# A change to a kernel

A Trainium2 kernel in raw Bass. Each change is traced through the code before it is run; then its result is given, and at the end why.

## The inputs

From the reference program:

~~~python
kernel_name = 'mk_lm_tower_d1_tok_ids2048_r4_351864'
~~~

The reference program's inputs, by name, type and shape:

~~~text
x: int32 [1, 2048]
L0_tok_emb_table: float32 [128, 512]
L0_tok_norm_weight: float32 [512]
L0_tok_proj_weight: float32 [512, 512]
L0_attn_Wq: float32 [16, 512, 32]
L0_attn_bq: float32 [16, 32]
L0_attn_Wk: float32 [16, 512, 32]
L0_attn_bk: float32 [16, 32]
L0_attn_Wv: float32 [16, 512, 32]
L0_attn_bv: float32 [16, 32]
L0_attn_Wo: float32 [512, 512]
L0_attn_bo: float32 [512]
L0_ffn_gate_w: float32 [512, 8]
L0_ffn_up_w: float32 [512, 2048]
L0_ffn_down_w: float32 [2048, 512]
L0_ffn_expert_weight: float32 [512, 512]
L0_ffn_ln_gamma: float32 [512]
L0_ffn_ln_beta: float32 [512]
~~~

## The kernel

This version passes the check below. Parts that the changes do not touch are left out, as marked.

~~~python
import concourse.bass as bass
from concourse import mybir
from contextlib import ExitStack
F32 = mybir.dt.float32
F16 = mybir.dt.float16
I32 = mybir.dt.int32
ALU = mybir.AluOpType
ACT = mybir.ActivationFunctionType
AX = mybir.AxisListType
ABSMAX = bass.bass_isa.ReduceOp.absmax
P = 128
SEQ = 2048
DM = 512
KC = DM // P
HEADS = 16
HD = DM // HEADS
INTER = 2048
IC = INTER // P
NEXP = 8
GT = 512
GROUPS = SEQ // GT
# ... lines 22 to 27 stand in the diff
XSHIFT = 11
RSHIFT = 17
# ... lines 30 to 32 left out
EPS_LN = 1e-5
def tower(nc, ids_col, emb, norm_w, proj_t, wq, wk, wv, bq, bk, bv, wo, bo, up, down, expert, gate, gamma, beta, out):
    ctx = ExitStack()
    with ctx:
        def sb(name, shape, dt):
            return ctx.enter_context(nc.sbuf_tensor(name, shape, dt))
        def sem(name):
            return ctx.enter_context(nc.semaphore(name))
        wo_hl = sb("wo_hl", [P, 2, KC, DM], F16)
        up_hl = sb("up_hl", [P, 2, KC, INTER], F16)
        ex_hl = sb("ex_hl", [P, 2, KC, DM], F16)
        dn_hl = sb("dn_hl", [P, 2, IC, DM], F16)
        gt_hl = sb("gt_hl", [P, 2, KC, NEXP], F16)
        sc_hl = sb("sc_hl", [P, 2, HEADS, P], F16)
        tk_hl = sb("tk_hl", [P, 2, DM], F16)
# ... lines 48 to 55 stand in the diff
        tokr = rawu[:, 0:1024].rearrange("p (b n) -> p b n", b=2)
        xrow = rawu[:, 1024:2048].rearrange("p (b n) -> p b n", b=2)
        h1 = rawu[:, 2048:4096].rearrange("p (j n) -> p j n", j=TILES)
        h1b = rawu[:, 4096:6144].rearrange("p (j n) -> p j n", j=TILES)
        xt_hl = rawu[:, 6144:8192].bitcast(F16).rearrange("p (a k t) -> p a k t", a=2, k=KC)
# ... lines 61 to 64 left out
        fin = rawd[:, 4096:5120].rearrange("p (b n) -> p b n", b=2)
        sq_hl = rawd[:, 5120:5120 + RING * DM].bitcast(F16).rearrange("p (b a n) -> p b a n", b=RING, a=2)
        gam = rawd[:, 5120 + RING * DM:5120 + RING * DM + DM]
        bet = rawd[:, 5120 + RING * DM + DM:5120 + RING * DM + 2 * DM]
        raww = yt_hl[:, :, :, :].rearrange("p a k n -> p (a k n)").bitcast(F32).rearrange("p (k n) -> p k n", k=KC)
        rawe = probT[:, 1]
        wflat = dn_hl[:, :, :, :].rearrange("p a k n -> p (a k n)").bitcast(F32).rearrange("p (w k n) -> p w k n", w=4, k=KC)
        pj_sb, wq_sb, wk_sb, wv_sb = (wflat[:, i] for i in range(4))
# ... lines 73 to 84 stand in the diff
        bv_sb = sflat[:, DM:2 * DM]
        qT = sflat[:, 2 * DM:3 * DM].rearrange("p (k v) -> p k v", k=KC)
# ... lines 87 to 89 left out
        ident = sb("ident", [P, P], F32)
# ... lines 91 to 97 left out
        rawg = sb("rawg", [P, KC, NEXP], F32)
        mxs = sb("mxs", [P, 4], F32)
        ssq = sb("ssq", [P, 4], F32)
        ams = sb("ams", [P, 4], F32)
        mx = sb("mx", [P, 8], F32)
        am = sb("am", [P, 8], F32)
        p2 = sb("p2", [P, 8], F32)
        inv = sb("inv", [P, 8], F32)
        scl = sb("scl", [P, 8], F32)
        kap = sb("kap", [P, 4], F32)
# ... lines 108 to 117 stand in the diff
        rsx = sb("rsx", [P, TILES], F32)
        bny = sb("bny", [P, TILES, 6], F32)
        mvy = sb("mvy", [P, TILES, 2], F32)
        vey = sb("vey", [P, TILES], F32)
        rsy = sb("rsy", [P, TILES], F32)
        top8 = sb("top8", [P, TILES, 8], F32)
        rout = sb("rout", [P, TILES], F32)
        nbias = sb("nbias", [P, TILES], F32)
        SC, TK, VL, WO, EX, GA, UP, DN = range(8)
        KO, KE, KY = range(3)
# ... lines 128 to 140 stand in the diff
            "s_whi", "s_wlo", "s_uphi", "s_uplo", "s_dnhi", "s_dnlo"))
        s_scored, s_added, s_max, s_exp, s_rec, s_norm, s_trn, s_pt = (sem(n) for n in (
            "s_scored", "s_added", "s_max", "s_exp", "s_rec", "s_norm", "s_trn", "s_pt"))
        s_pv, s_yh, s_yl = sem("s_pv"), sem("s_yh"), sem("s_yl")
        s_tg, s_wo, s_tokr, s_h1, s_bn, s_agg, s_ve, s_rs, s_x, s_xt, s_xh, s_xl, s_h1b = (sem(n) for n in (
# ... lines 146 to 153 stand in the diff
                return
            eng.wait_ge(s, value)
# ... lines 156 to 159 left out
        def _(sp):
            for b in range(2):
                sp.sem_inc(s_out[b], 16)
            def load(dst, src, name):
                sp.dma_start(dst, src).then_inc(ld[name], 16)
# ... lines 165 to 170 left out
            load(bqk[:, 1], bk, "bqk")
            load(wk_sb, wk.rearrange("(k p) n -> p k n", p=P), "wk")
# ... lines 173 to 179 stand in the diff
            load(rawd[:, :].rearrange("p (k n) -> p k n", k=IC), down.rearrange("(k p) n -> p k n", p=P), "dn")
            sp.wait_ge(s_dnlo, 4)
            load(gam, gamma.partition_broadcast(P), "gam")
            load(bet, beta.partition_broadcast(P), "gam")
            def store(g):
                for j in range(TILES):
                    sp.wait_ge(s_fin, g * TILES + j + 1)
                    sp.dma_start(out[bass.ds(g * GT + j * P, P), :], fin[:, j % 2]).then_inc(s_out[j % 2], 16)
            with sp.Fori(0, GROUPS) as g:
                store(g)
            for b in range(2):
                sp.wait_ge(s_out[b], 16 * (GROUPS * TILES // 2 + 1))
        @block.gpsimd
# ... lines 193 to 204 stand in the diff
            nc.gpsimd.affine_select(out=tri[:, :], in_=ones[:, :], compare_op=ALU.is_ge, fill=0.0, base=0,
                                    pattern=[[1, P]], channel_multiplier=-1).then_inc(s_pool0, 1)
            def rsqrt(dst, src, n):
                return nc.gpsimd.tensor_tensor(dst, src, half[:, 0:n], ALU.pow)
            def all_largest(dst, src, n):
                pool.wait_ge(s_mx, n)
                nc.gpsimd.partition_all_reduce(dst, src, P, ABSMAX).then_inc(s_am, 1)
            for i in range(3):
                pool.wait_ge(s_var0, i + 1)
# ... lines 214 to 225 stand in the diff
            pool.wait_ge(s_ams, 1)
            nc.gpsimd.tensor_tensor(ams[:, 0:2], ams[:, 0:2], ams[:, 2:4], ALU.add).then_inc(s_ams, 1)
# ... lines 228 to 237 stand in the diff
                                        rawd[:, k * 2048:(k + 1) * 2048].rearrange("p (k n) -> p k n", k=4),
                                        dn_hl[:, 0, 4 * k:4 * k + 4], ALU.subtract).then_inc(s_dnlo, 1)
            def row_norms(g):
                for j in range(TILES):
                    pool.wait_ge(s_ve, g * TILES + j + 1)
                    rsqrt(rsx[:, j:j + 1], vex[:, j:j + 1], 1).then_inc(s_rs, 1)
            def row_plus_beta(j, g):
                nc.gpsimd.tensor_tensor(h1b[:, j], h1[:, j], bet, ALU.add).then_inc(s_h1b, 1)
            def finish(j, g):
                pool.wait_ge(s_zn, g * TILES + j + 1)
                nc.gpsimd.tensor_tensor(y[:, j], y[:, j], gam, ALU.mult).then_inc(s_zg, 1)
                pool.wait_ge(s_zg, g * TILES + j + 1)
                pool.wait_ge(s_out[j % 2], g * (8 * TILES) + (j // 2 + 1) * 16)
                nc.gpsimd.tensor_tensor(fin[:, j % 2], y[:, j], h1b[:, j], ALU.add).then_inc(s_fin, 1)
            row_norms(0)
            pool.wait_ge(ld["gam"], 32)
            pool.wait_ge(s_h1, TILES)
            for j in range(TILES):
                row_plus_beta(j, 0)
            with pool.Fori(0, GROUPS - 1) as g:
# ... lines 258 to 271 stand in the diff
                if scale is None:
                    return nc.scalar.copy(dst, src)
                return nc.scalar.activation(dst, src, ACT.Copy, scale=scale)
            act.wait_ge(s_rowT, 1)
            copy(colT, psS[:, :]).then_inc(s_colT, 1)
            act.wait_ge(s_proj, 1)
            copy(tok[:, :], psT[:, :]).then_inc(s_psb, 1)
            def ln_counts(b, src):
                dst = lnc[:, 4 * b:4 * b + 4, :].rearrange("p j v -> p (j v)")
                act.wait_ge(s_cnt, b + 1)
                nc.scalar.activation(dst, src[:, :], ACT.Ln, bias=lnb[:, 0:1]).then_inc(s_lnraw, 1)
                act.wait_ge(s_lnraw, b + 1)
                need(act, s_lnc, b)
                nc.scalar.activation(unseen, dst, ACT.Relu, bias=lnb[:, 1:2], scale=-UNSEEN).then_inc(s_unseen, 1)
            ln_counts(0, bank[0])
            ln_counts(1, bank[1])
            for b in range(2):
                act.wait_ge(s_ohT, b + 1)
# ... lines 290 to 301 stand in the diff
                     bank[j][:, :].rearrange("p (c v) -> p c v", v=P), scl[:, SC:SC + 1]).then_inc(s_hi, 1)
            copy(tk_hl[:, 0], tok[:, :], scl[:, TK:TK + 1]).then_inc(s_hi, 1)
            ln_counts(2, psS)
            ln_counts(3, psT)
            def output_high():
                act.wait_ge(s_scl, 3)
                copy(wo_hl[:, 0], raww, scl[:, WO:WO + 1]).then_inc(s_whi, 1)
            def expert_high():
                act.wait_ge(s_lnc, 4)
                copy(ex_hl[:, 0], rawe, scl[:, EX:EX + 1]).then_inc(s_whi, 1)
                copy(gt_hl[:, 0], rawg[:, :, :], scl[:, GA:GA + 1]).then_inc(s_whi, 1)
            def down_squares(k):
                act.wait_ge(ld["dn"], 16)
                nc.scalar.activation(dn_hl[:, 1, 4 * k:4 * k + 4].rearrange("p k n -> p (k n)"),
                                     rawd[:, k * 2048:(k + 1) * 2048], ACT.Square,
# ... lines 317 to 327 stand in the diff
                ps = psT if bank_of is None else bank_of
                act.wait_ge(s_trn, g * UNITS + u + 1)
                if q >= 2 and j == 0:
                    act.wait_ge(s_pv, g * HQ + q - 1)
                copy(probT[:, q % 2, :, j * P:(j + 1) * P],
                     ps[:, :].rearrange("p (h t) -> p h t", h=4)).then_inc(s_pt, 1)
# ... lines 334 to 344 stand in the diff
                     psU[b][:, :].rearrange("p (k t) -> p k t", k=KC)).then_inc(s_xh, 1)
            def square(i, g):
                act.wait_ge(s_up, g * IC + i + 1)
                nc.scalar.activation(relu[:, i % 2], psU[i % 2][:, :], ACT.Relu,
                                     scale=2.0 ** -(XSHIFT + RSHIFT)).then_inc(s_relu, 1)
                act.wait_ge(s_relu, g * IC + i + 1)
                if i >= 2:
                    act.wait_ge(s_sl, g * IC + i - 1)
# ... lines 353 to 384 stand in the diff
            act.wait_ge(s_dnlo, 4)
# ... lines 386 to 396 stand in the diff
                    token_rows(j, g + 1)
                split_x(0, g + 1, 1)
# ... lines 399 to 401 left out
                split_x(3, g + 1, 0)
                for j in range(TILES):
# ... lines 404 to 411 stand in the diff
            def link(ins):
                chain[0] += 1
                ins.then_inc(s_dve, 1)
                dve.wait_ge(s_dve, chain[0])
            def largest(col, src, ax):
                return nc.vector.tensor_reduce(mx[:, col:col + 1], src, ax, ALU.max, apply_absolute_value=True)
# ... lines 418 to 421 left out
            def scales(a, b, n):
                dve.wait_ge(s_am, n)
                link(nc.vector.tensor_scalar(p2[:, a:b], am[:, a:b], 2.0 ** -100, 2.0 ** 100, ALU.max, ALU.min))
                link(nc.vector.tensor_scalar(p2[:, a:b].bitcast(I32), p2[:, a:b].bitcast(I32), 0x7F800000, None,
                                             ALU.bitwise_and))
                link(nc.vector.tensor_scalar(inv[:, a:b], p2[:, a:b], 2.0 ** -TOP, None, ALU.mult))
                link(nc.vector.tensor_scalar(scl[:, a:b].bitcast(I32), p2[:, a:b].bitcast(I32), 0x7F800000, None,
                                             ALU.bitwise_xor))
                link(nc.vector.tensor_scalar(scl[:, a:b], scl[:, a:b], 2.0 ** (TOP - 1), None, ALU.mult))
                nc.vector.tensor_scalar(p2[:, a:b], scl[:, a:b], 1.0, None, ALU.mult).then_inc(s_scl, 1)
# ... lines 432 to 462 left out
            dve.wait_ge(ld["bo"], 16)
# ... lines 464 to 466 left out
            def counts_done(b):
                lb = lnc[:, 4 * b:4 * b + 4, :].rearrange("p j v -> p (j v)")
                dve.wait_ge(s_unseen, b + 1)
# ... lines 470 to 475 stand in the diff
                last = nc.vector.tensor_scalar(qT[:, m], psU[0][:, m * P:(m + 1) * P], bqk[:, 0, m:m + 1], float(HD) ** -0.5,
                                               ALU.add, ALU.mult)
            last.then_inc(s_qk, 1)
            dve.wait_ge(s_qkv, 2)
# ... lines 480 to 497 stand in the diff
                low(sc_hl[:, 1].rearrange("p (c j) v -> p c j v", j=4)[:, :, j, :],
                    bank[j][:, :].rearrange("p (c v) -> p c v", v=P),
                    sc_hl[:, 0].rearrange("p (c j) v -> p c j v", j=4)[:, :, j, :], SC, s_hi, s_lo, j + 1)
# ... lines 501 to 514 stand in the diff
                link(nc.vector.tensor_scalar(kap[:, KO:KO + 1], inv[:, VL:VL + 1], inv[:, WO:WO + 1], None, ALU.mult))
                link(nc.vector.tensor_scalar(kap[:, KE:KE + 1], inv[:, GA:GA + 1], inv[:, EX:EX + 1],
# ... lines 517 to 520 left out
            def down_high(k):
                raw = rawd[:, k * 2048:(k + 1) * 2048].rearrange("p (k n) -> p k n", k=4)
                nc.vector.tensor_scalar(dn_hl[:, 0, 4 * k:4 * k + 4], raw, scl[:, DN:DN + 1], None, ALU.mult)
                nc.vector.tensor_scalar(raw, raw, scl[:, DN:DN + 1], None, ALU.mult).then_inc(s_dnhi, 1)
            def carry_wait():
                nc.vector.tensor_copy(carrier[:, :], half[:, 0:1])
# ... lines 527 to 553 stand in the diff
                dve.wait_ge(s_bn, g * TILES + j + 1)
                carry_wait()
                nc.vector.bn_aggr(mvx[:, j], bnx[:, j]).then_inc(s_agg, 1)
                dve.wait_ge(s_agg, g * TILES + j + 1)
                nc.vector.tensor_scalar(vex[:, j:j + 1], mvx[:, j, 1:2], EPS_LN, 2.0 ** (-2 * XSHIFT), ALU.add,
                                        ALU.mult).then_inc(s_ve, 1)
# ... lines 560 to 581 left out
            def low_square(i, g):
# ... lines 583 to 638 stand in the diff
            low_x(2, 0, 1)
            low_x(3, 0, 0)
            with dve.Fori(0, GROUPS - 1) as g:
                routing(g)
                for i in range(IC):
# ... lines 644 to 677 stand in the diff
            def split_product(dst, stat_hl, mov_hl, n, steps, start=True, stop=True):
                for k in range(steps):
                    for a, b in ((0, 0), (0, 1), (1, 0)):
                        last = mm(dst, stat_hl(a, k), mov_hl(b, k), start=start and k == 0 and a == b,
                                  stop=stop and k == steps - 1 and a == 1)
                return last
# ... lines 684 to 690 left out
            def token_columns(n):
                pe.wait_ge(s_row, n + 1)
# ... lines 693 to 699 stand in the diff
            for k in range(KC):
                last = mm(psT[:, :], colT[:, k], pj_sb[:, k], start=k == 0, stop=k == KC - 1)
# ... lines 702 to 734 left out
            def score(u, g, ps=psS, banks=1):
                q, j = u // TILES, u % TILES
                need(pe, s_added, g * UNITS + u + 1 - banks)
                if u == 0:
                    need(pe, s_tokr, g * TILES)
                t = bass.ds(g * GT + j * P, P)
                for a in range(2):
                    last = mm(ps[:, :], oht[:, t], sc_hl[:, a, 4 * q:4 * q + 4, :].rearrange("p h v -> p (h v)"),
                              start=a == 0, stop=a == 1)
                last.then_inc(s_scored, 1)
            def transpose_probs(u, g, alone=False):
                ps = psU[u % 2] if alone else psT
                pe.wait_ge(s_norm, g * UNITS + u + 1)
                if alone:
                    need(pe, s_pt, u - 1)
                else:
                    need(pe, s_pt, g * UNITS + u)
                    if u % TILES == 0 and u > 0:
                        pe.wait_ge(s_yl, g * HQ + u // TILES)
# ... lines 754 to 760 stand in the diff
                if alone:
                    need(pe, s_yl, q)
                for h in range(4):
                    c = (4 * q + h) * HD
# ... lines 765 to 772 stand in the diff
                    pe.wait_ge(s_tokr, g * TILES + j)
# ... lines 774 to 783 stand in the diff
                if bank_free is not None:
# ... lines 785 to 797 left out
            def up_chunk(i, g):
# ... lines 799 to 801 left out
                split_product(psU[i % 2][:, :], lambda a, k: up_hl[:, a, k, c], lambda b, k: xt_hl[:, b, k, :], GT,
                              KC).then_inc(s_up, 1)
            def down_tile(j, i, g):
                c = slice(j * P, (j + 1) * P)
                return split_product(psY[j][:, :], lambda a, k: sq_hl[:, i % RING, a, c],
                                     lambda b, k: dn_hl[:, b, i], DM, 1, start=i == 0, stop=i == IC - 1)
            def down_chunk(i, g):
                pe.wait_ge(s_sl, g * IC + i + 1)
# ... lines 810 to 840 stand in the diff
            pe.wait_ge(s_uplo, KC)
            pe.wait_ge(s_dnlo, 4)
            with pe.Fori(0, GROUPS - 1) as g:
# ... lines 844 to 857 stand in the diff
                attend(HQ - 1, g + 1)
# ... lines 859 to 875 stand in the diff
                up_chunk(i, GROUPS - 1)
                if i == 0:
# ... lines 878 to 886 stand in the diff
    import numpy as np
# ... lines 888 to 911 left out
~~~

## The check

Each version is built for the chip and then run in the instruction-level simulator with its race detector on. The run must end, and the outputs must be finite and agree with the reference within bounds. A version can fail by a data race, a semaphore race, a deadlock, NaN or inf, wrong values, a read of memory that it has not written, or a refusal by the build. The simulator fills memory that was never written with NaN and refuses most reads of bytes that still belong to an earlier tile.

## Change 1, to the kernel above

~~~diff
--- before.py
+++ after.py
@@ -22,6 +22,7 @@
 TILES = GT // P
 HQ = HEADS // 4
 UNITS = HQ * TILES
+UBUF = 4
 RING = 3
 EXPERT_BANK = (0, 1, 0, 0)
 TOP = 14
@@ -48,8 +49,7 @@
         oht = sb("oht", [P, SEQ], F16)
         lnc = sb("lnc", [P, SEQ // P, P], F32)
         val = sb("val", [P, DM], F32)
-        tadd = sb("tadd", [P, 2, 4, P], F32)
-        prob = sb("prob", [P, 2, 4, P], F32)
+        prob = sb("prob", [P, UBUF, 4, P], F32)
         probT = sb("probT", [P, 2, 4, GT], F32)
         yt_hl = sb("yt_hl", [P, 2, HQ, GT], F16)
         rawu = sb("rawu", [P, KC * INTER], F32)
@@ -73,12 +73,11 @@
         exf = ex_hl[:, :, :, :].rearrange("p a k n -> p (a k n)")
         ohr = exf[:, 0:2048].rearrange("p (j v) -> p j v", v=P)
         unseen = exf[:, 2048:3072].bitcast(F32)
-        tflat = tadd[:, :, :, :].rearrange("p b j v -> p (b j v)")
         pflat = prob[:, :, :, :].rearrange("p b j v -> p (b j v)")
-        row = tflat[:, 0:DM]
-        nrm = tflat[:, DM:2 * DM]
-        colT = pflat[:, 0:DM].rearrange("p (k v) -> p k v", k=KC)
-        kT = pflat[:, DM:2 * DM].rearrange("p (k v) -> p k v", k=KC)
+        row = pflat[:, 0:DM]
+        nrm = pflat[:, DM:2 * DM]
+        colT = pflat[:, 2 * DM:3 * DM].rearrange("p (k v) -> p k v", k=KC)
+        kT = pflat[:, 3 * DM:4 * DM].rearrange("p (k v) -> p k v", k=KC)
         tok = sb("tok", [P, DM], F32)
         sflat = sc_hl[:, :, :, :].rearrange("p a h v -> p (a h v)").bitcast(F32)
         bo_sb = sflat[:, 0:DM]
@@ -108,10 +107,14 @@
         stat = sb("stat", [P, 2, 8], F32)
         bn0 = sb("bn0", [P, 6], F32)
         carrier = sb("carrier", [P, 1], F32)
+        root = sb("root", [P, 4], F32)
+        ssw = sb("ssw", [P, 2], F32)
+        amw = sb("amw", [P, 2], F32)
+        nmean = sb("nmean", [P, TILES], F32)
         half = sb("half", [P, TILES], F32)
-        nmax = sb("nmax", [P, 2, 4], F32)
-        rsum = sb("rsum", [P, 2, 4], F32)
-        rinv = sb("rinv", [P, 2, 4], F32)
+        nmax = sb("nmax", [P, UBUF, 4], F32)
+        rsum = sb("rsum", [P, UBUF, 4], F32)
+        rinv = sb("rinv", [P, UBUF, 4], F32)
         bnx = sb("bnx", [P, TILES, 6], F32)
         mvx = sb("mvx", [P, TILES, 2], F32)
         vex = sb("vex", [P, TILES], F32)
@@ -128,13 +131,13 @@
         bank = [ctx.enter_context(nc.psum_tensor(f"bank{i}", [P, 512], F32)) for i in range(8)]
         psY, psU, psS, psT = bank[0:4], bank[4:6], bank[6], bank[7]
         ld = {n: sem("ld_" + n) for n in ("idc", "emb", "nw", "proj", "wq", "wk", "wv", "bqk", "bv", "bo",
-                                          "wo", "up", "gate", "ex", "dn", "gam")}
+                                          "wo", "up0", "up1", "up2", "up3", "gate", "ex", "dn", "gam")}
         s_iota, s_pool0, s_dve, s_act = sem("s_iota"), sem("s_pool0"), sem("s_dve"), sem("s_act")
         s_ohr, s_cnt, s_lnraw, s_unseen, s_lnc = (sem(n) for n in ("s_ohr", "s_cnt", "s_lnraw", "s_unseen", "s_lnc"))
         s_var0, s_rs0, s_row, s_rowT, s_colT, s_proj, s_psb = (sem(n) for n in (
             "s_var0", "s_rs0", "s_row", "s_rowT", "s_colT", "s_proj", "s_psb"))
         s_qkv, s_qk, s_tab, s_ohT, s_oht = sem("s_qkv"), sem("s_qk"), sem("s_tab"), sem("s_ohT"), sem("s_oht")
-        s_vsum, s_ssq, s_ams = sem("s_vsum"), sem("s_ssq"), sem("s_ams")
+        s_vsum, s_ssq, s_ams, s_ssw, s_amw = (sem(n) for n in ("s_vsum", "s_ssq", "s_ams", "s_ssw", "s_amw"))
         s_mx, s_am, s_scl = sem("s_mx"), sem("s_am"), sem("s_scl")
         s_hi, s_lo, s_val = sem("s_hi"), sem("s_lo"), sem("s_val")
         s_whi, s_wlo, s_uphi, s_uplo, s_dnhi, s_dnlo = (sem(n) for n in (
@@ -146,8 +149,8 @@
             "s_tg", "s_wo", "s_tokr", "s_h1", "s_bn", "s_agg", "s_ve", "s_rs", "s_x", "s_xt", "s_xh", "s_xl", "s_h1b"))
         s_gate, s_top, s_rout, s_up, s_relu, s_sq, s_sh, s_sl, s_dn, s_ex, s_moe = (sem(n) for n in (
             "s_gate", "s_top", "s_rout", "s_up", "s_relu", "s_sq", "s_sh", "s_sl", "s_dn", "s_ex", "s_moe"))
-        s_yev, s_bny, s_aggy, s_vey, s_rsy, s_nb, s_zn, s_zg, s_fin = (sem(n) for n in (
-            "s_yev", "s_bny", "s_aggy", "s_vey", "s_rsy", "s_nb", "s_zn", "s_zg", "s_fin"))
+        s_dt, s_yev, s_bny, s_aggy, s_vey, s_rsy, s_nb, s_zn, s_zg, s_fin = (sem(n) for n in (
+            "s_dt", "s_yev", "s_bny", "s_aggy", "s_vey", "s_rsy", "s_nb", "s_zn", "s_zg", "s_fin"))
         s_out = [sem("s_out0"), sem("s_out1")]
         def need(eng, s, value):
             if isinstance(value, int) and value <= 0:
@@ -173,7 +176,8 @@
             load(wv_sb, wv.rearrange("(k p) n -> p k n", p=P), "wv")
             load(bv_sb, bv.partition_broadcast(P), "bv")
             load(bo_sb, bo.partition_broadcast(P), "bo")
-            load(rawu[:, :].rearrange("p (k n) -> p k n", k=KC), up.rearrange("(k p) n -> p k n", p=P), "up")
+            for k in range(KC):
+                load(rawu[:, k * INTER:(k + 1) * INTER], up[k * P:(k + 1) * P, :], f"up{k}")
             load(raww, wo.rearrange("(k p) n -> p k n", p=P), "wo")
             load(rawe, expert.rearrange("(k p) n -> p k n", p=P), "ex")
             load(rawg[:, :, :], gate.rearrange("(k p) n -> p k n", p=P), "gate")
@@ -193,12 +197,13 @@
         def _(pool):
             nc.gpsimd.iota(iota_vi, [[1, P]], base=0, channel_multiplier=0).then_inc(s_iota, 1)
             nc.gpsimd.memset(half[:, :], -0.5).then_inc(s_pool0, 1)
+            nc.gpsimd.memset(root[:, :], 0.5).then_inc(s_pool0, 1)
             nc.gpsimd.memset(ident[:, :], 0.0).then_inc(s_pool0, 1)
             nc.gpsimd.memset(identh, 0.0).then_inc(s_pool0, 1)
             nc.gpsimd.memset(ones[:, :], 1.0).then_inc(s_pool0, 1)
             nc.gpsimd.memset(lnb[:, 0:1], TINY).then_inc(s_pool0, 1)
             nc.gpsimd.memset(lnb[:, 1:2], -10 * UNSEEN).then_inc(s_pool0, 1)
-            pool.wait_ge(s_pool0, 6)
+            pool.wait_ge(s_pool0, 7)
             for m in (ident[:, :], identh):
                 nc.gpsimd.affine_select(out=m, in_=m, compare_op=ALU.not_equal, fill=1.0, base=0,
                                         pattern=[[-1, P]], channel_multiplier=1).then_inc(s_pool0, 1)
@@ -214,12 +219,18 @@
                 rsqrt(stat[:, 1, i:i + 1], stat[:, 0, i:i + 1], 1).then_inc(s_rs0, 1)
             all_largest(am[:, UP:UP + 1], mx[:, UP:UP + 1], 1)
             all_largest(am[:, SC:VL + 1], mx[:, SC:VL + 1], 2)
-            all_largest(am[:, WO:GA + 1], mx[:, WO:GA + 1], 3)
             def up_low(k):
                 pool.wait_ge(s_uphi, k + 1)
                 nc.gpsimd.tensor_tensor(up_hl[:, 1, k], rawu[:, k * INTER:(k + 1) * INTER], up_hl[:, 0, k],
                                         ALU.subtract).then_inc(s_uplo, 1)
-            for k in range(KC - 1):
+            up_low(0)
+            pool.wait_ge(s_mx, 3)
+            nc.gpsimd.partition_all_reduce(am[:, GA:GA + 1], mx[:, GA:GA + 1], P, ABSMAX).then_inc(s_amw, 1)
+            pool.wait_ge(s_ssw, 2)
+            nc.gpsimd.partition_all_reduce(amw[:, :], ssw[:, :], P, ABSMAX).then_inc(s_amw, 1)
+            pool.wait_ge(s_amw, 2)
+            nc.gpsimd.tensor_tensor(am[:, WO:EX + 1], amw[:, :], root[:, 0:2], ALU.pow).then_inc(s_am, 1)
+            for k in range(1, KC):
                 up_low(k)
             pool.wait_ge(s_ssq, 4)
             nc.gpsimd.partition_all_reduce(ams[:, :], ssq[:, :], P, ABSMAX).then_inc(s_ams, 1)
@@ -228,10 +239,7 @@
             pool.wait_ge(s_ams, 2)
             nc.gpsimd.tensor_tensor(ams[:, 0:1], ams[:, 0:1], ams[:, 1:2], ALU.add).then_inc(s_ams, 1)
             pool.wait_ge(s_ams, 3)
-            rsqrt(ams[:, 1:2], ams[:, 0:1], 1).then_inc(s_ams, 1)
-            pool.wait_ge(s_ams, 4)
-            nc.gpsimd.tensor_tensor(am[:, DN:DN + 1], ams[:, 0:1], ams[:, 1:2], ALU.mult).then_inc(s_am, 1)
-            up_low(KC - 1)
+            nc.gpsimd.tensor_tensor(am[:, DN:DN + 1], ams[:, 0:1], root[:, 0:1], ALU.pow).then_inc(s_am, 1)
             for k in range(4):
                 pool.wait_ge(s_dnhi, k + 1)
                 nc.gpsimd.tensor_tensor(dn_hl[:, 1, 4 * k:4 * k + 4],
@@ -258,14 +266,15 @@
                 row_norms(g + 1)
                 pool.wait_ge(s_vey, g + 1)
                 rsqrt(rsy[:, :], vey[:, :], TILES).then_inc(s_rsy, 1)
+                pool.wait_ge(s_rsy, g + 1)
+                nc.gpsimd.tensor_tensor(nbias[:, :], nmean[:, :], rsy[:, :], ALU.mult).then_inc(s_nb, 1)
                 for j in range(TILES):
                     finish(j, g)
                     pool.wait_ge(s_fin, g * TILES + j + 1)
                     row_plus_beta(j, g + 1)
-            pool.wait_ge(s_vey, GROUPS)
-            rsqrt(rsy[:, :], vey[:, :], TILES).then_inc(s_rsy, 1)
             for j in range(TILES):
-                finish(j, GROUPS - 1)
+                pool.wait_ge(s_vey, GROUPS + j)
+                rsqrt(rsy[:, j:j + 1], vey[:, j:j + 1], 1).then_inc(s_rsy, 1)
         @block.scalar
         def _(act):
             def copy(dst, src, scale=None):
@@ -290,12 +299,17 @@
                 copy(oht[:, b * 1024:(b + 1) * 1024], psU[b][:, :].bitcast(F16)).then_inc(s_oht, 1)
             act.wait_ge(s_rowT, 2)
             copy(colT, psS[:, :]).then_inc(s_colT, 1)
+            for n, (w, l) in enumerate(((raww, "wo"), (rawe, "ex"))):
+                act.wait_ge(ld[l], 16)
+                nc.scalar.activation(up_hl[:, 1, n], w.rearrange("p k n -> p (k n)"), ACT.Square,
+                                     accum_out=ssw[:, n:n + 1]).then_inc(s_ssw, 1)
             def up_high(k):
                 act.wait_ge(s_scl, 1)
                 raw = rawu[:, k * INTER:(k + 1) * INTER]
                 copy(up_hl[:, 0, k], raw, scl[:, UP:UP + 1])
                 copy(raw, raw, scl[:, UP:UP + 1]).then_inc(s_uphi, 1)
-            up_high(0)
+            for k in range(3):
+                up_high(k)
             act.wait_ge(s_scl, 2)
             for j in range(4):
                 copy(sc_hl[:, 0].rearrange("p (c j) v -> p c j v", j=4)[:, :, j, :],
@@ -317,11 +331,9 @@
                                      accum_out=ssq[:, k:k + 1]).then_inc(s_ssq, 1)
             def exps(u, g):
                 act.wait_ge(s_max, g * UNITS + u + 1)
-                if u >= 2:
-                    act.wait_ge(s_trn, g * UNITS + u - 1)
                 for h in range(4):
-                    last = nc.scalar.activation(prob[:, u % 2, h, :], tadd[:, u % 2, h, :], ACT.Exp,
-                                                bias=nmax[:, u % 2, h:h + 1], accum_out=rsum[:, u % 2, h:h + 1])
+                    last = nc.scalar.activation(prob[:, u % UBUF, h, :], prob[:, u % UBUF, h, :], ACT.Exp,
+                                                bias=nmax[:, u % UBUF, h:h + 1], accum_out=rsum[:, u % UBUF, h:h + 1])
                 last.then_inc(s_exp, 1)
             def evac_probs(u, g, bank_of=None):
                 q, j = u // TILES, u % TILES
@@ -334,11 +346,11 @@
             def evac_y(q, g):
                 act.wait_ge(s_pv, g * HQ + q + 1)
                 copy(yt_hl[:, 0, q], psT[:, :]).then_inc(s_yh, 1)
-            def token_rows(j, g):
+            def token_rows(j, g, ps=psS):
                 act.wait_ge(s_tg, g * TILES + j + 1)
                 if j >= 2:
                     act.wait_ge(s_h1, g * TILES + j - 1)
-                copy(tokr[:, j % 2], psS[:, :], inv[:, TK:TK + 1]).then_inc(s_tokr, 1)
+                copy(tokr[:, j % 2], ps[:, :], inv[:, TK:TK + 1]).then_inc(s_tokr, 1)
             def split_x(j, g, b):
                 act.wait_ge(s_xt, g * TILES + j + 1)
                 copy(xt_hl[:, 0, :, j * P:(j + 1) * P],
@@ -353,32 +365,35 @@
                 nc.scalar.activation(sqr[:, i % 2], relu[:, i % 2], ACT.Square).then_inc(s_sq, 1)
                 act.wait_ge(s_sq, g * IC + i + 1)
                 if i >= RING:
-                    act.wait_ge(s_dn, g * IC + i - RING + 1)
+                    act.wait_ge(s_dn, g * (IC - 1) + i - RING + 1)
                 copy(sq_hl[:, i % RING, 0], sqr[:, i % 2]).then_inc(s_sh, 1)
             def shared_norm(j, g):
                 act.wait_ge(s_nb, g + 1)
                 nc.scalar.activation(y[:, j], y[:, j], ACT.Identity, scale=rsy[:, j:j + 1],
                                      bias=nbias[:, j:j + 1]).then_inc(s_zn, 1)
             exps(0, 0)
+            up_high(3)
+            exps(1, 0)
             for u in range(UNITS):
-                if u < UNITS - 1:
-                    exps(u + 1, 0)
+                if u < UNITS - 2:
+                    exps(u + 2, 0)
+                if u == 4:
+                    act.wait_ge(s_wlo, 3)
+                if u % TILES == 0 and u > 0:
+                    evac_y(u // TILES - 1, 0)
                 evac_probs(u, 0, psU[u % 2])
                 if u == 0:
                     output_high()
                 if u == 1:
                     expert_high()
-                if u in (2, 4, 6):
-                    up_high(u // 2)
-                if u in (7, 8, 9, 10):
-                    down_squares(u - 7)
-                if u % TILES == TILES - 1:
-                    evac_y(u // TILES, 0)
+                if u in (5, 6, 7, 8):
+                    down_squares(u - 5)
+            evac_y(HQ - 1, 0)
             act.wait_ge(s_uplo, KC)
             for j in range(3):
-                token_rows(j, 0)
+                token_rows(j, 0, psY[j % 2])
             split_x(0, 0, 1)
-            token_rows(3, 0)
+            token_rows(3, 0, psY[1])
             split_x(1, 0, 1)
             split_x(2, 0, 1)
             split_x(3, 0, 0)
@@ -386,11 +401,11 @@
             with act.Fori(0, GROUPS - 1) as g:
                 for i in range(IC):
                     square(i, g)
+                    if i > TILES and i % TILES == 1:
+                        evac_y(i // TILES - 1, g + 1)
+                    exps(i, g + 1)
                     if i > 0:
                         evac_probs(i - 1, g + 1)
-                        if (i - 1) % TILES == TILES - 1:
-                            evac_y((i - 1) // TILES, g + 1)
-                    exps(i, g + 1)
                 evac_probs(UNITS - 1, g + 1)
                 evac_y(HQ - 1, g + 1)
                 for j in range(3):
@@ -404,8 +419,6 @@
                     shared_norm(j, g)
             for i in range(IC):
                 square(i, GROUPS - 1)
-            for j in range(TILES):
-                shared_norm(j, GROUPS - 1)
         @block.vector
         def _(dve):
             chain = [0]
@@ -470,6 +483,12 @@
                 nc.vector.tensor_tensor(lb, lb, unseen, ALU.subtract).then_inc(s_lnc, 1)
             counts_done(0)
             counts_done(1)
+            for k in range(KC):
+                dve.wait_ge(ld[f"up{k}"], 16)
+                link(nc.vector.tensor_reduce(mxs[:, k:k + 1], rawu[:, k * INTER:(k + 1) * INTER], AX.X, ALU.max,
+                                             apply_absolute_value=True))
+            largest(UP, mxs[:, :], AX.X).then_inc(s_mx, 1)
+            dve.wait_ge(s_mx, 1)
             dve.wait_ge(ld["bqk"], 32)
             dve.wait_ge(s_qkv, 1)
             for m in range(KC):
@@ -480,18 +499,18 @@
             for m in range(KC):
                 last = nc.vector.tensor_scalar(kT[:, m], psU[1][:, m * P:(m + 1) * P], bqk[:, 1, m:m + 1], None, ALU.add)
             last.then_inc(s_qk, 1)
+            scales(UP, UP + 1, 1)
             dve.wait_ge(s_qkv, 3)
             dve.wait_ge(ld["bv"], 16)
             nc.vector.tensor_tensor(val[:, :], psT[:, :], bv_sb, ALU.add).then_inc(s_vsum, 1)
             dve.wait_ge(s_vsum, 1)
             link(largest(VL, val[:, :], AX.X))
-            dve.wait_ge(ld["up"], 16)
-            largest(UP, rawu[:, :], AX.X).then_inc(s_mx, 1)
             dve.wait_ge(s_tab, 1)
             for j in range(4):
                 link(nc.vector.tensor_reduce(mxs[:, j:j + 1], bank[j][:, :], AX.X, ALU.max, apply_absolute_value=True))
             largest(SC, mxs[:, :], AX.X).then_inc(s_mx, 1)
-            scales(UP, UP + 1, 1)
+            dve.wait_ge(ld["gate"], 16)
+            largest(GA, rawg[:, :, :], AX.XY).then_inc(s_mx, 1)
             scales(SC, VL + 1, 2)
             nc.vector.tensor_scalar(val[:, :], val[:, :], scl[:, VL:VL + 1], None, ALU.mult).then_inc(s_val, 1)
             for j in range(4):
@@ -501,14 +520,9 @@
             low(tk_hl[:, 1], tok[:, :], tk_hl[:, 0], TK, s_hi, s_lo, 5)
             counts_done(2)
             counts_done(3)
-            dve.wait_ge(ld["wo"], 16)
-            link(largest(WO, raww, AX.XY))
-            dve.wait_ge(ld["ex"], 16)
-            link(largest(EX, rawe, AX.XY))
-            dve.wait_ge(ld["gate"], 16)
-            largest(GA, rawg[:, :, :], AX.XY).then_inc(s_mx, 1)
-            def output_expert_low():
+            def output_low():
                 low(wo_hl[:, 1], raww, wo_hl[:, 0], WO, s_whi, s_wlo, 1)
+            def expert_low():
                 low(ex_hl[:, 1], rawe, ex_hl[:, 0], EX, s_whi, s_wlo, 2)
                 low(gt_hl[:, 1], rawg[:, :, :], gt_hl[:, 0], GA, s_whi, s_wlo, 3)
             def undo_factors():
@@ -527,27 +541,26 @@
             def bias_and_max(u, g, ps=psS):
                 tile = g * TILES + u % TILES
                 dve.wait_ge(s_scored, g * UNITS + u + 1)
-                if u >= 2:
-                    dve.wait_ge(s_exp, g * UNITS + u - 1)
+                need(dve, s_trn, g * UNITS + u + 1 - UBUF)
                 nc.vector.scalar_tensor_tensor(
-                    tadd[:, u % 2], ps[:, :].rearrange("p (h v) -> p h v", h=4), inv[:, SC:SC + 1],
+                    prob[:, u % UBUF], ps[:, :].rearrange("p (h v) -> p h v", h=4), inv[:, SC:SC + 1],
                     lnc[:, bass.ds(tile, 1), :].broadcast_to([P, 4, P]), ALU.mult, ALU.add).then_inc(s_added, 1)
                 dve.wait_ge(s_added, g * UNITS + u + 1)
-                nc.vector.tensor_reduce(nmax[:, u % 2], tadd[:, u % 2], AX.X, ALU.max, negate=True).then_inc(s_max, 1)
+                nc.vector.tensor_reduce(nmax[:, u % UBUF], prob[:, u % UBUF], AX.X, ALU.max, negate=True).then_inc(s_max, 1)
             def normalise(u, g):
                 dve.wait_ge(s_exp, g * UNITS + u + 1)
-                nc.vector.reciprocal(rinv[:, u % 2], rsum[:, u % 2]).then_inc(s_rec, 1)
+                nc.vector.reciprocal(rinv[:, u % UBUF], rsum[:, u % UBUF]).then_inc(s_rec, 1)
                 dve.wait_ge(s_rec, g * UNITS + u + 1)
-                nc.vector.tensor_tensor(prob[:, u % 2], prob[:, u % 2],
-                                        rinv[:, u % 2].unsqueeze(2).broadcast_to([P, 4, P]), ALU.mult).then_inc(s_norm, 1)
+                nc.vector.tensor_tensor(prob[:, u % UBUF], prob[:, u % UBUF],
+                                        rinv[:, u % UBUF].unsqueeze(2).broadcast_to([P, 4, P]), ALU.mult).then_inc(s_norm, 1)
             def low_y(q, g):
                 dve.wait_ge(s_yh, g * HQ + q + 1)
                 nc.vector.tensor_tensor(yt_hl[:, 1, q], psT[:, :], yt_hl[:, 0, q], ALU.subtract).then_inc(s_yl, 1)
-            def residual(j, g):
+            def residual(j, g, ps=psT):
                 dve.wait_ge(s_wo, g * TILES + j + 1)
                 dve.wait_ge(s_tokr, g * TILES + j + 1)
                 need(dve, s_h1b, g * TILES)
-                nc.vector.scalar_tensor_tensor(h1[:, j], psT[:, :], kap[:, KO:KO + 1], tokr[:, j % 2], ALU.mult,
+                nc.vector.scalar_tensor_tensor(h1[:, j], ps[:, :], kap[:, KO:KO + 1], tokr[:, j % 2], ALU.mult,
                                                ALU.add).then_inc(s_h1, 1)
                 dve.wait_ge(s_h1, g * TILES + j + 1)
                 nc.vector.bn_stats(bnx[:, j], h1[:, j]).then_inc(s_bn, 1)
@@ -583,56 +596,67 @@
                 dve.wait_ge(s_sh, g * IC + i + 1)
                 nc.vector.tensor_tensor(sq_hl[:, i % RING, 1], sqr[:, i % 2], sq_hl[:, i % RING, 0],
                                         ALU.subtract).then_inc(s_sl, 1)
-            def expert_rows(j, g):
+            def expert_rows(j, g, ps=None):
                 if j == 0:
                     dve.wait_ge(s_rout, g + 1)
                 dve.wait_ge(s_h1b, g * TILES + j + 1)
                 dve.wait_ge(s_ex, g * TILES + j + 1)
-                nc.vector.tensor_scalar(y[:, j], psU[EXPERT_BANK[j]][:, :], rout[:, j:j + 1], None, ALU.mult).then_inc(s_moe, 1)
-            def finish(g):
-                dve.wait_ge(s_dn, (g + 1) * IC)
-                for j in range(TILES):
-                    dve.wait_ge(s_moe, g * TILES + j + 1)
-                    nc.vector.scalar_tensor_tensor(y[:, j], psY[j][:, :], kap[:, KY:KY + 1], y[:, j], ALU.mult,
-                                                   ALU.add).then_inc(s_yev, 1)
-                for j in range(TILES):
-                    dve.wait_ge(s_yev, g * TILES + j + 1)
-                    nc.vector.bn_stats(bny[:, j], y[:, j]).then_inc(s_bny, 1)
+                nc.vector.tensor_scalar(y[:, j], (ps or psU[EXPERT_BANK[j]])[:, :], rout[:, j:j + 1], None, ALU.mult).then_inc(s_moe, 1)
+            def shared_rows(j, g):
+                dve.wait_ge(s_dt, g * TILES + j + 1)
+                dve.wait_ge(s_moe, g * TILES + j + 1)
+                nc.vector.scalar_tensor_tensor(y[:, j], psY[j][:, :], kap[:, KY:KY + 1], y[:, j], ALU.mult,
+                                               ALU.add).then_inc(s_yev, 1)
+                dve.wait_ge(s_yev, g * TILES + j + 1)
+                nc.vector.bn_stats(bny[:, j], y[:, j]).then_inc(s_bny, 1)
+            def shared_norm(g):
                 dve.wait_ge(s_bny, (g + 1) * TILES)
                 carry_wait()
                 for j in range(TILES):
                     last = nc.vector.bn_aggr(mvy[:, j], bny[:, j])
                 last.then_inc(s_aggy, 1)
                 dve.wait_ge(s_aggy, g + 1)
+                nc.vector.tensor_scalar(nmean[:, :], mvy[:, :, 0], -1.0, None, ALU.mult)
                 nc.vector.tensor_scalar(vey[:, :], mvy[:, :, 1], EPS_LN, None, ALU.add).then_inc(s_vey, 1)
-                dve.wait_ge(s_rsy, g + 1)
-                nc.vector.scalar_tensor_tensor(nbias[:, :], mvy[:, :, 0], -1.0, rsy[:, :], ALU.mult,
-                                               ALU.mult).then_inc(s_nb, 1)
-            bias_and_max(0, 0, psY[0])
-            bias_and_max(1, 0, psY[1])
+            def last_rows(j, g):
+                shared_rows(j, g)
+                dve.wait_ge(s_bny, g * TILES + j + 1)
+                link(nc.vector.bn_aggr(mvy[:, j], bny[:, j]))
+                nc.vector.tensor_scalar(vey[:, j:j + 1], mvy[:, j, 1:2], EPS_LN, None, ALU.add).then_inc(s_vey, 1)
+                link(nc.vector.scalar_tensor_tensor(y[:, j], y[:, j], mvy[:, j, 0:1], gam, ALU.subtract, ALU.mult))
+                dve.wait_ge(s_rsy, g + j + 1)
+                dve.wait_ge(s_h1b, g * TILES + j + 1)
+                dve.wait_ge(s_out[j % 2], g * (8 * TILES) + (j // 2 + 1) * 16)
+                nc.vector.scalar_tensor_tensor(fin[:, j % 2], y[:, j], rsy[:, j:j + 1], h1b[:, j], ALU.mult,
+                                               ALU.add).then_inc(s_fin, 1)
+            for u in range(3):
+                bias_and_max(u, 0, psY[u])
             for u in range(UNITS):
                 normalise(u, 0)
-                if u < UNITS - 2:
-                    bias_and_max(u + 2, 0, psY[(u + 2) % 4])
+                if u < UNITS - 3:
+                    bias_and_max(u + 3, 0, psY[(u + 3) % 4])
+                if u % TILES == 0 and u > 0:
+                    low_y(u // TILES - 1, 0)
                 if u == 0:
                     scales(WO, GA + 1, 3)
                 if u == 2:
-                    output_expert_low()
-                if u == 12:
+                    output_low()
+                if u == 3:
+                    expert_low()
+                if u == 11:
                     scales(DN, DN + 1, 4)
-                if u in (12, 13, 14, 15):
-                    down_high(u - 12)
-                if u % TILES == TILES - 1:
-                    low_y(u // TILES, 0)
+                if u in (11, 12, 13, 14):
+                    down_high(u - 11)
+            low_y(HQ - 1, 0)
             undo_factors()
             dve.wait_ge(s_uplo, KC)
-            residual(0, 0)
-            residual(1, 0)
+            residual(0, 0, psY[2])
+            residual(1, 0, psY[3])
             layer_norm(0, 0)
-            residual(2, 0)
+            residual(2, 0, psY[2])
             low_x(0, 0, 1)
             layer_norm(1, 0)
-            residual(3, 0)
+            residual(3, 0, psY[3])
             low_x(1, 0, 1)
             layer_norm(2, 0)
             layer_norm(3, 0)
@@ -644,34 +668,39 @@
                     if i > 0:
                         normalise(i - 1, g + 1)
                     bias_and_max(i, g + 1)
+                    if i > TILES and i % TILES == 1:
+                        low_y(i // TILES - 1, g + 1)
                     low_square(i, g)
-                    if i > 0 and (i - 1) % TILES == TILES - 1:
-                        low_y((i - 1) // TILES, g + 1)
                 normalise(UNITS - 1, g + 1)
                 expert_rows(0, g)
                 expert_rows(1, g)
                 low_y(HQ - 1, g + 1)
                 expert_rows(2, g)
                 residual(0, g + 1)
+                shared_rows(0, g)
                 residual(1, g + 1)
                 layer_norm(0, g + 1)
+                shared_rows(1, g)
                 residual(2, g + 1)
                 low_x(0, g + 1, 1)
                 layer_norm(1, g + 1)
+                shared_rows(2, g)
                 residual(3, g + 1)
                 low_x(1, g + 1, 1)
                 layer_norm(2, g + 1)
                 layer_norm(3, g + 1)
                 expert_rows(3, g)
                 low_x(2, g + 1, 1)
+                shared_rows(3, g)
                 low_x(3, g + 1, 0)
-                finish(g)
+                shared_norm(g)
             routing(GROUPS - 1)
             for i in range(IC):
                 low_square(i, GROUPS - 1)
+                if i < TILES:
+                    expert_rows(i, GROUPS - 1, psT)
             for j in range(TILES):
-                expert_rows(j, GROUPS - 1)
-            finish(GROUPS - 1)
+                last_rows(j, GROUPS - 1)
         @block.tensor
         def _(pe):
             mm = nc.tensor.matmul
@@ -693,7 +722,7 @@
                 for k in range(KC):
                     last = nc.tensor.transpose(psS[:, k * P:(k + 1) * P], row[:, k * P:(k + 1) * P], ident[:, :])
                 last.then_inc(s_rowT, 1)
-            pe.wait_ge(s_pool0, 9)
+            pe.wait_ge(s_pool0, 10)
             token_columns(0)
             pe.wait_ge(ld["proj"], 16)
             pe.wait_ge(s_colT, 1)
@@ -754,7 +783,7 @@
                     if u == 0:
                         need(pe, s_h1, g * TILES)
                 for h in range(4):
-                    last = nc.tensor.transpose(ps[:, h * P:(h + 1) * P], prob[:, u % 2, h, :], ident[:, :])
+                    last = nc.tensor.transpose(ps[:, h * P:(h + 1) * P], prob[:, u % UBUF, h, :], ident[:, :])
                 last.then_inc(s_trn, 1)
             def attend(q, g, alone=False):
                 pe.wait_ge(s_pt, g * UNITS + (q + 1) * TILES)
@@ -765,8 +794,12 @@
                     last = mm(psT[HD * h:HD * (h + 1), :], val[:, c:c + HD], probT[:, q % 2, h, :],
                               start=True, stop=True)
                 last.then_inc(s_pv, 1)
-            def attention_out(j, g):
-                if j == 0:
+            def attention_out(j, g, alone=False):
+                psK, psO = (psY[j % 2], psY[2 + j % 2]) if alone else (psS, psT)
+                if alone:
+                    pe.wait_ge(s_yl, HQ)
+                    need(pe, s_h1, j - 1)
+                elif j == 0:
                     pe.wait_ge(s_yl, (g + 1) * HQ)
                     pe.wait_ge(s_added, (g + 1) * UNITS)
                 else:
@@ -774,10 +807,10 @@
                     pe.wait_ge(s_h1, g * TILES + j)
                 t = bass.ds(g * GT + j * P, P)
                 for a in range(2):
-                    last = mm(psS[:, :], oht[:, t], tk_hl[:, a], start=a == 0, stop=a == 1)
+                    last = mm(psK[:, :], oht[:, t], tk_hl[:, a], start=a == 0, stop=a == 1)
                 last.then_inc(s_tg, 1)
                 c = slice(j * P, (j + 1) * P)
-                split_product(psT[:, :], lambda a, k: yt_hl[:, a, k, c], lambda b, k: wo_hl[:, b, k], DM,
+                split_product(psO[:, :], lambda a, k: yt_hl[:, a, k, c], lambda b, k: wo_hl[:, b, k], DM,
                               KC).then_inc(s_wo, 1)
             def transpose_rows(j, g, b, bank_free):
                 pe.wait_ge(s_x, g * TILES + j + 1)
@@ -810,31 +843,34 @@
                 for j in range(TILES):
                     last = down_tile(j, i, g)
                 last.then_inc(s_dn, 1)
-            def expert_product(j, g):
-                if j < 2:
+            def expert_product(j, g, ps=None):
+                if ps is not None:
+                    pe.wait_ge(s_moe, g * TILES + j)
+                elif j < 2:
                     pe.wait_ge(s_relu, g * IC + IC - 1 + j)
                 else:
                     pe.wait_ge(s_moe, g * TILES + 2 * j - 3)
                 c = slice(j * P, (j + 1) * P)
-                split_product(psU[EXPERT_BANK[j]][:, :], lambda a, k: xt_hl[:, a, k, c], lambda b, k: ex_hl[:, b, k], DM,
+                split_product((ps or psU[EXPERT_BANK[j]])[:, :], lambda a, k: xt_hl[:, a, k, c], lambda b, k: ex_hl[:, b, k], DM,
                               KC).then_inc(s_ex, 1)
             pe.wait_ge(s_lo, 5)
             pe.wait_ge(s_val, 1)
-            score(0, 0, psY[0], 4)
-            score(1, 0, psY[1], 4)
+            for u in range(3):
+                score(u, 0, psY[u], 4)
             for u in range(UNITS):
-                if u < UNITS - 2:
-                    score(u + 2, 0, psY[(u + 2) % 4], 4)
+                if u < UNITS - 3:
+                    score(u + 3, 0, psY[(u + 3) % 4], 4)
                 if u == 2:
                     pe.wait_ge(s_unseen, 4)
                 transpose_probs(u, 0, True)
-                if u % TILES == TILES - 1:
-                    attend(u // TILES, 0, True)
+                if u % TILES == 0 and u > 0:
+                    attend(u // TILES - 1, 0, True)
+            attend(HQ - 1, 0, True)
             pe.wait_ge(s_wlo, 3)
             for j in range(3):
-                attention_out(j, 0)
+                attention_out(j, 0, True)
             transpose_rows(0, 0, 1, None)
-            attention_out(3, 0)
+            attention_out(3, 0, True)
             transpose_rows(1, 0, 1, (s_xl, 1))
             transpose_rows(2, 0, 1, (s_xl, 2))
             transpose_rows(3, 0, 0, None)
@@ -844,14 +880,14 @@
                 gate_logits(g)
                 for i in range(IC):
                     up_chunk(i, g)
+                    if i > TILES and i % TILES == 1:
+                        attend(i // TILES - 1, g + 1)
                     if i == 0:
                         pe.wait_ge(s_rout, g + 1)
                     score(i, g + 1)
                     if i > 0:
+                        down_chunk(i - 1, g)
                         transpose_probs(i - 1, g + 1)
-                        down_chunk(i - 1, g)
-                        if (i - 1) % TILES == TILES - 1:
-                            attend((i - 1) // TILES, g + 1)
                 expert_product(0, g)
                 transpose_probs(UNITS - 1, g + 1)
                 expert_product(1, g)
@@ -859,17 +895,17 @@
                 expert_product(2, g)
                 attention_out(0, g + 1)
                 pe.wait_ge(s_sl, g * IC + IC)
-                down_tile(0, IC - 1, g)
+                down_tile(0, IC - 1, g).then_inc(s_dt, 1)
                 attention_out(1, g + 1)
-                down_tile(1, IC - 1, g)
+                down_tile(1, IC - 1, g).then_inc(s_dt, 1)
                 attention_out(2, g + 1)
                 transpose_rows(0, g + 1, 1, (s_moe, g * TILES + 2))
-                down_tile(2, IC - 1, g)
+                down_tile(2, IC - 1, g).then_inc(s_dt, 1)
                 attention_out(3, g + 1)
                 transpose_rows(1, g + 1, 1, (s_xl, g * TILES + TILES + 1))
                 expert_product(3, g)
                 transpose_rows(2, g + 1, 1, (s_xl, g * TILES + TILES + 2))
-                down_tile(3, IC - 1, g).then_inc(s_dn, 1)
+                down_tile(3, IC - 1, g).then_inc(s_dt, 1)
                 transpose_rows(3, g + 1, 0, (s_moe, g * TILES + 4))
             gate_logits(GROUPS - 1)
             for i in range(IC):
@@ -878,9 +914,11 @@
                     pe.wait_ge(s_rout, GROUPS)
                 if i > 0:
                     down_chunk(i - 1, GROUPS - 1)
+                if i < TILES:
+                    expert_product(i, GROUPS - 1, psT)
+            pe.wait_ge(s_sl, GROUPS * IC)
             for j in range(TILES):
-                expert_product(j, GROUPS - 1)
-            down_chunk(IC - 1, GROUPS - 1)
+                down_tile(j, IC - 1, GROUPS - 1).then_inc(s_dt, 1)
 def kernel(x, L0_tok_emb_table, L0_tok_norm_weight, L0_tok_proj_weight, L0_attn_Wq, L0_attn_bq, L0_attn_Wk,
            L0_attn_bk, L0_attn_Wv, L0_attn_bv, L0_attn_Wo, L0_attn_bo, L0_ffn_gate_w, L0_ffn_up_w, L0_ffn_down_w,
            L0_ffn_expert_weight, L0_ffn_ln_gamma, L0_ffn_ln_beta):
~~~

### Trace

1. Hunks in order.
- UBUF=4. `tadd` goes and `prob` becomes [P,4,4,P]. `row/nrm/colT/kT` become the four prob slots.
- `root, ssw, amw, nmean` are added. `nmax/rsum/rinv` get 4 slots.
- `up` is loaded as four DMAs with `ld["up0..3"]`. Semaphores `s_ssw, s_amw, s_dt` are new.
- Pool: one more memset (`s_pool0` 7, PE waits 10), WO/EX maxima by norm, `pow` 0.5, an `nbias` multiply, and a per-tile rsqrt at the tail.
- ACT: squares of wo/ex into `up_hl[:,1,0..1]`, and new places for `up_high`, `exps`, `evac_y`, `down_squares`. `square` counts `s_dn` by 15. The last `shared_norm` is removed.
- DVE: UP maximum by chunk, `shared_rows`, `shared_norm`, `last_rows`.
- PE: prologue attention_out on psY, score lead 3, later attend, `s_dt`, last experts on psT.

2. Space. `tadd`+`prob` was 4096+4096 bytes and is now 8192. The rest adds 16+8+8+16+96 = 144 bytes per partition. The printed large tensors give 207,488 bytes of about 212,992. The small printed ones are near 1 KiB, and lines 91 to 97 are left out, so the total cannot be formed. The growth is tiny.

3. Does an alias in `prob` get overwritten too early? `bias_and_max(0..2)` writes slots 0 to 2 (row, nrm, colT) and u=3 writes kT. Each waits `s_scored`, from a score that PE issues after its transposes of `row` and its matmuls on colT and kT. Matmuls complete in program order, so those reads are over. The printed views of 512 floats each fit 2048 floats.

4. `s_pool0`: seven memsets, two selects and `tri` make 10, and PE waits 10. Pool waits 7 before the selects, which covers `root` too. Any DVE wait on this semaphore would be in lines left out.

5. Largest values. DVE increments `s_mx` for UP (1), SC (2) and GA (3). `mxs` is reused by SC after `dve.wait_ge(s_mx, 1)`. Pool increments `s_am` at UP, SC:VL, the WO/EX pow, and DN: 1, 2, 3, 4. The third also follows `pool.wait_ge(s_amw, 2)`, so am[GA] is written before `scales(WO, GA + 1, 3)`. WO=3 and EX=4 match the two columns of `amw`. The norm is at least the maximum, so fp16 cannot overflow, and the scale stays a power of two. sqrt(2048)≈45 costs a few bits of range, which the hi/lo split bears.

6. Squares land in `up_hl[:,1,0..1]`. `up_low(0)` rewrites chunk 0 after `s_uphi` 1, and chunk 1 follows `s_uphi` 2. Both increments come from ACT instructions behind the squares in a strict FIFO. Sources `raww` and `rawe` are covered by `act.wait_ge(ld[l], 16)`. An early alias in `up_hl` in left-out lines cannot be judged.

7. Could the prologue lock? Pool waits `s_mx` 2, then `s_uphi` 1. ACT `up_high(0)` needs `s_scl` 1, from DVE after `s_am` 1. No ring. Then `s_mx` 3 and `s_ssw` 2 come freely. `up_high(3)` waits nothing from pool's later work.

8. wo's raw bytes are yt_hl and expert's are probT[:,1]. `evac_y(0,0)` and `evac_probs(4)` overwrite them at ACT u=4, after `act.wait_ge(s_wlo, 3)`. DVE sets that at u=3, after bias(6) and normalise(3), which needs exps(3), done at ACT u=1. `expert_low` needs `s_whi` 3 from ACT u=1. Closed for both race and deadlock.

9. Prologue trips.
- u=0: score(3) needs `s_added` 0, and bias(3) needs no `s_trn`.
- u=4: PE runs score(7) (`s_added` 4), transpose(4) (`s_norm` 5, `s_pt` 3), and attend(0) (`s_pt` 4). DVE runs normalise(4), bias(7) with `s_trn` 4, and low_y(0). ACT runs exps(6) with `s_max` 7 from DVE u=3, then evac_y(0).
- u=15: no score is left, then attend(3), evac_y(3), low_y(3).

Slot u%4 is freed by transposing u-4, exactly `u+1-UBUF`. In-place exp follows `s_max`, and rsum's old value was read before that DVE increment.

10. down: squares run at ACT u=5..8 and `scales(DN)` at DVE u=11. ACT reaches u=8 without DVE u=11, so there is no cycle. `rawd` is rewritten only after `s_am` 4, behind `s_ssq` 4.

11. attention_out alone: `s_yl` 4 follows DVE bias(15), so psY has been read. j=2 waits `s_h1` 1 and j=3 waits 2. Each residual waited `s_tokr`, so both the psK and psO of j-2 are free. Readers use psY[0],[1],[0],[1] and [2],[3],[2],[3], which match. The first down_tile comes after transpose_rows(3), which needs `s_x` 4 and so residual(3). tokr and h1 overlay rawu behind `s_uplo` KC.

12. Loop, i=5: PE attend(0) needs `s_pt` +4 from ACT i=4. ACT evac_y(0) precedes exps(5). DVE does bias(5), then low_y(0), then low_square(5). PE score(5) precedes transpose(4), which waits `s_yl` for psT. down_chunk(4) needs `s_sl` 5 from DVE i=4. i=9 and 13 repeat this, and i=0 has no u-1 work. After the loop transpose(15) has `s_pt` 15 from ACT i=15, then attend(3). No ring.

13. `s_dn` now rises 15 per group and ACT waits `g*(IC-1)+i-2`: for g=1, i=3 that is 16, chunk 0 of group 1. Slots for i<3 are guarded by `s_up`, behind the last down_tiles on PE.

14. Loop tail. `s_dt` g*4+1 comes after attention_out(0), and DVE asks after residual(0). Tile 1 is asked after layer_norm(0), and tile 2 after layer_norm(1). Tile 3 is asked after low_x(2), whose transpose PE issues before down_tile(3); low_x(3) follows. psY reuse stays behind `s_rout`, which DVE raises after `shared_norm(g)`.

15. nmean: DVE writes it before the `s_vey` increment, and pool reads it after waiting. Its next write follows the `s_h1b` waits, behind finish. Pool waits `s_rsy` before reading rsy.

16. Last group. expert_product(j) on psT waits `s_moe` 12+j, so the bank was read. The first use follows residual(3) through `s_x`. expert_rows(0) waits `s_h1b` 13, which pool gives after ACT's shared_norm(0,2), ahead of ACT's last squares. Free.

17. last_rows: `s_dt` 13..16, `s_bny` 13..16, `s_vey` 3+1..7 against pool's GROUPS+j = 4..7, and `s_rsy` 4..7. `gam` was loaded before pool's first `s_h1b`, which DVE waited for. (y-mean)*gam is linked before its read, then *rsy + h1b gives the right formula.

18. `s_fin` has two incrementing engines. Could SP's wait 13 be met by mixed increments? DVE waited `s_h1b` 16, and pool issued that after `s_fin` 12. Ordered, and fin's writes as well. `s_out` 96+16 and 96+32 match one initial 16 plus 32 per group.

19. bn_aggr in last_rows has no `carry_wait()`, unlike the other two printed uses. The Trainium skill does not say why one would be needed. `carry_wait` is defined after the left-out early statistics, and the waits here are static numbers. A residual doubt about the build.

20. Weighing: every count and reuse traced closes. The riskiest new access is the DVE write of `fin` beside pool's, closed by `dve.wait_ge(s_h1b, g * TILES + j + 1)` with pool's `pool.wait_ge(s_fin, ...)`. Residual risks are the missing carry, space, and left-out aliases. The forecast is a pass.

Verdict before the run: it passes the check (chance of passing: 82 in 100).

### Result

The version passed the check.

## Why change 1 passed

A near version failed with a data race:

~~~text
RaceCondition: Single-core race (core 0)
READ(bny) without proper synchronization with prior op WRITE(bny) which is DVE instruction #636, but this READ is only synchronized with DVE instructions through #635.
Prior Instruction I-1865 : DVE BNStats wait:S[s_yev]>=13 out=[dt.float32@bny_set:[[24, 128], [1, 6]]] in=[dt.float32@rawd_set+2048:[[8192, 128], [1, 512]]]  update:S[s_bny]++1
Current Instruction I-1866 : DVE BNStatsAggregate out=[dt.float32@mvy_set:[[8, 128], [1, 2]]] in=[dt.float32@bny_set:[[24, 128], [1, 6]]]  update:S[s_dve]++1
~~~

From that version to this one:

~~~diff
--- before.py
+++ after.py
@@ -621,4 +621,5 @@
             def last_rows(j, g):
                 shared_rows(j, g)
+                dve.wait_ge(s_bny, g * TILES + j + 1)
                 link(nc.vector.bn_aggr(mvy[:, j], bny[:, j]))
                 nc.vector.tensor_scalar(vey[:, j:j + 1], mvy[:, j, 1:2], EPS_LN, None, ALU.add).then_inc(s_vey, 1)
~~~

The weak place is the new `last_rows`. `shared_rows` ends with `nc.vector.bn_stats(bny[:, j], y[:, j]).then_inc(s_bny, 1)`, and the next DVE data instruction is `bn_aggr(mvy[:, j], bny[:, j])`, which reads that result on the same engine. The line `dve.wait_ge(s_bny, g * TILES + j + 1)` keeps it right. With g=3 it asks for 13, 14, 15, 16, the value each tile's own `bn_stats` brings.

The near version lacks only that line. Its message shows I-1865, BNStats, waiting `S[s_yev]>=13` and incrementing `s_bny`, then I-1866, BNStatsAggregate, reading `bny`. That wait on `s_yev` orders DVE work only through #635, while the write is #636. The value 13 makes it tile 0 of the last group.

The rule is in the Trainium skill's VectorE page: the DRAIN after a DVE op does not make a same-engine read-after-write safe; a semaphore does. The message enforces the same. In the groups inside the loop, `dve.wait_ge(s_bny, (g + 1) * TILES)` in the DVE `shared_norm` does this job; the starting kernel's `finish` had that same wait for every group. The following read of `mvy` is covered by `link`. What a chip would return without the wait is not run.

The trace in hindsight. The forecast was right. Step 17 decided it, but thinly: it lists "`s_bny` 13..16", which recounts correctly for g=3, without saying that this wait orders the `bn_aggr` read of `bny` behind `bn_stats`. Step 20 instead named the `fin` write as the riskiest access; that is closed too, but the near failure lay on `bny`. The pass settles step 19's doubt about the missing `carry_wait()` and step 2's about space, for build and simulator. Steps 2, 3, 4, 6 and 14 lean in part on left-out lines (the size of `rawd`, other users of the aliased slots, `s_pool0` waits, and `routing`).

To carry over. When a per-group DVE reduction is split into per-tile calls, check that each tile's `bn_aggr` still waits for its own `bn_stats`, since an earlier wait on another semaphore does not cover the instruction directly in front.
